# A change to a kernel

A Trainium2 kernel in raw Bass. Each change is traced through the code before it is run; then its result is given, and at the end why.

## The inputs

The reference program's inputs, by name, type and shape:

~~~text
x: float32 [1, 1024, 128]
ctx_1024: float32 [1, 6404, 128]
g_xattn: float32 [1]
g_ffn: float32 [1]
L0_xattn_Wq: float32 [128, 128]
L0_xattn_Wkv: float32 [16, 128]
L0_xattn_Wc: float32 [128, 128]
L0_ffn_rW1: float32 [128, 512]
L0_ffn_rb1: float32 [512]
L0_ffn_rW2: float32 [512, 512]
L0_ffn_rb2: float32 [512]
L0_ffn_rW3: float32 [512, 8]
L0_ffn_rb3: float32 [8]
L0_ffn_eW1: float32 [8, 128, 512]
L0_ffn_eb1: float32 [8, 512]
L0_ffn_eW2: float32 [8, 512, 128]
L0_ffn_eb2: float32 [8, 128]
~~~

## The kernel

This version passes the check below. Parts that the changes do not touch are left out, as marked.

~~~python
from contextlib import ExitStack
import concourse.bass as bass
from concourse import mybir
F32 = mybir.dt.float32
F32R = mybir.dt.float32r
BF16 = mybir.dt.bfloat16
U32 = mybir.dt.uint32
ALU = mybir.AluOpType
ACT = mybir.ActivationFunctionType
AX = mybir.AxisListType
P = 128
D = 128
TOK = 1024
NT = TOK // P
M = 6404
PAIRS = M // 2
NKV = -(-PAIRS // P)
TAIL = PAIRS - (NKV - 1) * P
H, DH = 16, 8
HALF = 512
NL = TOK // HALF
SCALE = 1.0 / (DH ** 0.5)
EPS = 1e-5
HID = 4 * D
KH = HID // P
E, TOPK = 8, 2
CAP = int(TOK / E * 1.25)
SLOTS = E * CAP
NS = SLOTS // P
NG, GH = 4, 4
RS = 32
W = 256
NQ = TOK // W
TQ = W // P
HB = HALF // W
NCH = 8
CH_ENDS = [2 * -(-PAIRS * (c + 1) // (2 * NCH)) for c in range(NCH)]
CHUNKS = [(0 if c == 0 else CH_ENDS[c - 1], CH_ENDS[c]) for c in range(NCH)]
CHUNK = max(e - b for b, e in CHUNKS)
MID = CHUNKS[NCH // 2][0]
NKG = -(-PAIRS // HALF)
LOWEST = -3.0e38
SEARCHED = NT - 2
STEP = CHUNKS[1][1] - CHUNKS[1][0]
LEAD = 5
FAR = 16384.0
def program(nc, x, ctx_mem, g_xattn, g_ffn, Wq, Wkv, Wc, rW1, rb1, rW2, rb2, rW3, rb3, eW1, eb1, eW2, eb2, out):
    kv = ctx_mem.rearrange("a m d -> (a m) d")
    kv_pairs = ctx_mem.rearrange("a (r two) d -> (a r) (two d)", two=2)
    xf = x.rearrange("a l d -> (a l) d")
    outf = out.rearrange("a l d -> (a l) d")
    with ExitStack() as stack:
        def sb(name, shape, dt=F32):
            return stack.enter_context(nc.sbuf_tensor(name, shape, dt))
        def sem(name):
            return stack.enter_context(nc.semaphore(name))
        ps = stack.enter_context(nc.psum_tensor("ps", [P, 8 * HALF], F32))
        def bank(b, n=1):
            return ps[:, b * HALF:(b + n) * HALF]
        ident = sb("ident", [P, P])
# ... lines 61 to 64 left out
        C_WQ, C_WC, C_WKV, C_B, C_ROW = 0, 128, 256, 272, 320
# ... lines 66 to 76 left out
        rw1_sb = sb("rw1_sb", [P, HID])
        rw2_sb = sb("rw2_sb", [P, KH, HID])
        rw3_sb = sb("rw3_sb", [P, KH, RS])
        fold = sb("fold", [P, E])
        ew1_sb = sb("ew1_sb", [P, E, HID])
        ew2_sb = sb("ew2_sb", [P, E, KH, D])
# ... lines 83 to 86 left out
        def sba(name, shape, dt=F32):
            return attention.enter_context(nc.sbuf_tensor(name, shape, dt))
        kv_nat = sba("kv_nat", [P, NKV, 2, D])
        shared = sba("shared", [P, 4 * PAIRS], F32R)
# ... lines 91 to 98 left out
        kd_blk = sba("kd_blk", [P, GH, HALF], F32R)
        q_rows = sba("q_rows", [P, NG, TOK], F32R)
        with ExitStack() as early:
            gain = early.enter_context(nc.sbuf_tensor("gain", [P, 3, CHUNK], F32))
            q_nat = early.enter_context(nc.sbuf_tensor("q_nat", [P, NT, D], F32))
            sel_hi = early.enter_context(nc.sbuf_tensor("sel_hi", [P, H, RS], F32R))
            sel_lo = early.enter_context(nc.sbuf_tensor("sel_lo", [P, H, RS], F32R))
            pick_p = early.enter_context(nc.sbuf_tensor("pick_p", [P, NT, P], BF16))
        k_blk = sba("k_blk", [P, GH, TOK], F32R)
# ... lines 108 to 131 left out
        first = sba("first", [P, NT + 1], BF16)
# ... lines 133 to 154 left out
        k_one = sba("k_one", [P, 1])
        v_ext = sba("v_ext", [P, NT, RS])
        mx = sba("mx", [P, NT, H])
        nm_hi = shared[0:H, 0:TOK]
        nm_lo = shared[0:H, TOK:2 * TOK]
        kd_a = shared[:, 2 * TOK:2 * TOK + HALF]
        chosen = kd_blk[:].bitcast(F32)[:, 0:2, 0:CHUNK]
        m_rows = [nc.dram_tensor(f"m_rows{i}", [P * NCH, CHUNK], F32) for i in range(SEARCHED)]
        kv_flat = kv_nat[:].rearrange("p t two d -> p (t two d)")
        m_all = (kv_flat[:, 0:PAIRS], kv_flat[:, PAIRS:2 * PAIRS])
        probs = [s[:, 0:GH * W].rearrange("p (j l) -> p j l", j=GH)
                 for s in (kv_flat, kv_flat[:, GH * W:], kv_flat[:, 20 * W:], id_row)]
        av = kv_flat[:, 8 * W:16 * W].rearrange("p (a g l) -> p a g l", a=2, g=NG)
        mem = kv_flat[:, 16 * W:16 * W + TOK].rearrange("p (t d) -> p t d", t=NT)
        memT = kv_flat[:, 16 * W + TOK:16 * W + 2 * TOK]
        k_dense = kv_flat[:, 0:TOK]
        kd_dense = kv_flat[:, TOK:TOK + HALF]
        memT_d = kv_flat[:, 16 * W + 2 * TOK:16 * W + 2 * TOK + HALF]
        rise = kv_flat[:, 16 * W:16 * W + 4 * HALF].rearrange("p (b k) -> p b k", b=4)
        rden = sba("rden", [P, H])
        att = sba("att", [P, D])
        attT = sba("attT", [P, P])
        attention.close()
        routed = sb("routed", [P, NS, D])
        dT = sb("dT", [P, SLOTS])
        hh = sb("hh", [P, 2, KH, CAP])
        eoT = sb("eoT", [P, SLOTS])
        with ExitStack() as hidden:
            h1 = hidden.enter_context(nc.sbuf_tensor("h1", [P, KH, TOK], F32))
            h2 = hidden.enter_context(nc.sbuf_tensor("h2", [P, KH, TOK], F32))
# ... lines 185 to 222 left out
        xn_rows = nc.dram_tensor("xn_rows", [TOK, D], F32)
# ... lines 224 to 238 left out
        s_first = sem("first_ready"); s_slot = sem("slots_product"); s_pk = sem("picks_ready")
        s_rows = sem("rows_product"); s_count = sem("row_count_ready"); s_idxc = sem("row_list_ready")
        s_mem = [sem(f"mem_gathered{j}") for j in range(4)]
        s_mT = sem("mem_transposed"); s_mTs = sem("memT_copied"); s_mkv = sem("mkv_product")
        s_ka = sem("keys_rounded"); s_kb = sem("key_blocks01_ready"); s_kdn = sem("keys_dense"); s_kb_act = sem("key_block2_ready"); s_kb_pool = sem("key_block3_ready"); s_kdd = sem("key_differences_dense"); s_kdb_act = sem("key_difference_block2"); s_kdb_pool = sem("key_difference_block3"); s_vp = sem("values_product"); s_vx = sem("weighted_values_ready"); s_md = sem("memT_differences"); s_kdp = sem("key_differences_product"); s_kda = sem("key_differences_rounded"); s_kdb = sem("key_difference_blocks"); s_p1d = sem("rises_product"); s_p1r = sem("rises_ready")
        s_p1 = sem("logits_for_max_ready"); s_p1u = sem("logits_for_max_used")
        s_nmrow = [sem(f"minus_max_row{L}") for L in range(NQ)]
        s_lg = sem("logits_ready"); s_ex = sem("probs_ready"); s_avd = sem("av_done"); s_avc = sem("av_copied")
        s_avT = sem("av_transposed"); s_att = sem("att_ready"); s_attT = sem("att_transposed"); s_attTs = sem("attT_copied")
        s_wc = sem("projected"); s_x1 = sem("x1_ready")
        s_dve = sem("dve_step"); s_dveb = sem("dve_attention_step"); s_pool = sem("pool_step")
        s_h1 = sem("h1_products"); s_h1s = sem("h1_ready"); s_h2 = sem("h2_products"); s_h2s = sem("h2_ready")
        s_rz = sem("router_columns_zeroed"); s_rp = sem("router_chunk_products"); s_rps = sem("router_chunks_copied"); s_fold = sem("fold_ready")
# ... lines 252 to 261 left out
        KV_PIECE = 5
# ... lines 263 to 266 left out
        def item_of(e, k):
            return KH * e + k + turned_for[e].stop
        def item_of_turn(t):
            e = next(e for e in range(E) if t in turned_for[e])
            return KH * e + t
        combine_at = lambda i: ((0, 1, 2, 7)[i // 2] * HALF + (i % 2) * 2 * D)
        def turned_by(c):
            return 2 * -(-CHUNKS[c][1] // HALF)
        def turns_at(c):
            upto = [4, 6, 8, 10, 11, 13, 2 * NKG, 2 * NKG]
            return range(upto[c - 1], upto[c])
        def max_jobs(T):
            jobs, together = [], 2 if T <= 4 else 1
            for i in range(NT):
                h, mine = 0, []
                while h < H:
                    w = together if i < TQ or i == TQ and len(mine) <= LEAD else 1
                    mine.append((i, (h // GH, h % GH, h % GH + w)))
                    h += w
                if i:
                    mine.insert(1, (i - 1, None))
                jobs += mine
            return jobs + [(NT - 1, None)]
        def opening_of(T):
            return max_turns(T)[0] + LEAD
        def by_rise(T, m):
            return max_jobs(T)[m][1] is not None and m < opening_of(T)
        def places(T, m):
            return 4 if m < opening_of(T) else 3 if T <= 4 else 2
        def job_bank(T, m):
            return m % places(T, m) * (1 if m >= opening_of(T) and T <= 4 else 2)
        def logit_banks(T):
            return (3, 4, 5) if T <= 4 else (4, 5)
        def weighed_at(T, u):
            b = 3 if T == 3 else 2
            return range(u - b, u) if u and u % b == 0 and u <= NQ * NG * T else range(0)
        def rises_before(T, m):
            return sum(by_rise(T, k) for k in range(m))
        def max_turns(T):
            jobs = max_jobs(T)
            return [jobs.index((TQ * (q + 1) - 1, None)) + 1 for q in range(NQ)]
        def jobs_at(T, step):
            first, last = opening_of(T), (NQ - 1) * NG * T - 2
            def upto(x):
                return first + -(-(len(max_jobs(T)) - first) * min(x + 1, last) // last)
            return range(0 if step < 0 else upto(step - 1), upto(step))
        HIDDEN_AT = {0: [(1, 0)], 1: [(1, 1), (1, 2)], 2: [(1, 3)], 4: [(2, 0)], 6: [(2, 1)], 8: [(2, 2)]}
        def by_count(eng, emit):
            with eng.register("rows_" + str(eng.engine).split(".")[-1]) as reg:
                eng.wait_ge(s_count, 1)
                eng.reg_load(reg, n_rows[0:1, 0:1])
                n = eng.snap(reg, min_val=1, max_val=TOK)
                with eng.If(n <= 3 * P):
                    emit(3)
                with eng.Else():
                    with eng.If(n <= 4 * P):
                        emit(4)
                    with eng.Else():
                        emit(NT)
        @block.sync
        def _(sp):
# ... lines 328 to 335 left out
                         kv_pairs[(NKV - 1) * P:PAIRS, :]).then_inc(s_kv[5], 16)
            for i in range(SEARCHED):
                for c in range(NCH):
                    sp.wait_ge(s_scu, i * NCH + c + 1)
                    sp.dma_start(m_rows[i].rearrange("(p c) k -> p c k", c=NCH)[:, c, :],
                                 m_all[i % 2][:, c * STEP:c * STEP + CHUNK]).then_inc(s_mst[i], 16)
            def minus_max_rows(T):
                for q, done in enumerate(max_turns(T)):
                    sp.wait_ge(s_p1u, done)
                    cols = slice(q * W, (q + 1) * W)
                    for r, src in ((3 * DH, nm_hi), (3 * DH + 1, nm_lo)):
                        sp.dma_start(q_rows[r:P:RS, :, cols].bitcast(F32), src[:, cols].bitcast(F32)
                                     ).then_inc(s_nmrow[q], 16)
                    if q == 0:
                        sp.dma_start(rw1_sb[:], rW1).then_inc(s_w, 16)
                        sp.dma_start(rw2_sb[:], rW2.rearrange("(k p) n -> p k n", p=P)).then_inc(s_w, 16)
                        sp.wait_ge(s_rz, 1)
                        sp.dma_start(rw3_sb[:, :, 0:E], rW3.rearrange("(k p) n -> p k n", p=P)).then_inc(s_w, 16)
                        sp.dma_start(ew1_sb[:], eW1.rearrange("e c h -> c e h")).then_inc(s_w, 16)
                    if q == 1:
                        sp.dma_start(ew2_sb[:], eW2.rearrange("e (k p) c -> p e k c", p=P)).then_inc(s_w, 16)
            by_count(sp, minus_max_rows)
            for half in range(NL):
                sp.wait_ge(s_xn, NT + 4 * (half + 1))
                sp.dma_start(xn_rows[half * HALF:(half + 1) * HALF, :].rearrange("(t p) d -> p t d", p=P),
                             xn[:, 4 * half:4 * half + 4, :]).then_inc(s_xst, 16)
            for c in range(NT // 2):
                sp.wait_ge(s_fin, 2 * c + 2)
                sp.dma_start(outf[2 * c * P:2 * (c + 1) * P, :].rearrange("(t p) d -> p t d", p=P),
                             fin[:, 2 * c:2 * c + 2, :]).then_inc(s_out, 16)
            sp.wait_ge(s_out, 16 * NT // 2)
        @block.gpsimd
        def _(pool):
            n = [0]
            def link(ins):
                n[0] += 1
                ins.then_inc(s_pool, 1)
                pool.wait_ge(s_pool, n[0])
# ... lines 374 to 380 left out
            for half in range(NL):
                pool.wait_ge(s_ve, half + 1)
                t = slice(4 * half, 4 * half + 4)
                pool.tensor_tensor(rstd[:, t], var_eps[:, t], minus_half[:, t], ALU.pow).then_inc(s_rstd, 1)
            pool.memset(rw3_sb[:], 0.0).then_inc(s_rz, 1)
            pool.wait_ge(s_xn, NT // 2)
            for j in range(6):
                pool.wait_ge(s_kv[j], 16)
                r, tiles = (P, slice(j * KV_PIECE, (j + 1) * KV_PIECE)) if j < 5 else (TAIL, slice(NKV - 1, NKV))
                pool.tensor_tensor(kv_nat[0:r, tiles, 1, :], kv_nat[0:r, tiles, 1, :], kv_nat[0:r, tiles, 0, :],
                                   ALU.subtract).then_inc(s_kd, 1)
            link(pool.iota(iota8_i[:], pattern=[[1, E]], base=0, channel_multiplier=0))
            pool.tensor_copy(iota8[:], iota8_i[:]).then_inc(s_const, 1)
# ... lines 394 to 419 left out
            def gather_chunk(i):
                b2 = i % 2
                pool.wait_ge(s_cr, i + 1)
                pool.wait_ge(s_mst[i], 16 * NCH)
                pool.indirect_dma_start(out=chosen[:, b2, :], out_offset=None, in_=m_rows[i][:, :],
                                        in_offset=bass.IndirectOffsetOnAxis(ap=chunk_row[:, b2:b2 + 1], axis=0)
                                        ).then_inc(s_ch[b2], 16)
            def gather_pair(i):
                b2 = i % 2
                pool.wait_ge(s_at, i + 1)
                pool.indirect_dma_start(out=pair[:, b2, :], out_offset=None, in_=kv_pairs,
                                        in_offset=bass.IndirectOffsetOnAxis(ap=at[:, b2:b2 + 1], axis=0)
                                        ).then_inc(s_pair[b2], 16)
            def products_of(i):
                b2 = i % 2
                pool.wait_ge(s_pair[b2], 16 * (i // 2 + 1))
                link(pool.tensor_tensor(pair[:, b2, D:], pair[:, b2, D:], pair[:, b2, 0:D], ALU.subtract))
                pool.wait_ge(s_qn, i // 4 + 1)
                pool.tensor_tensor(pair[:, b2, 0:D], pair[:, b2, D:], q_nat[:, i, :], ALU.mult).then_inc(s_dots, 1)
            def index_of(i):
                link(pool.tensor_copy(at_f[:], at[:, i % 2:i % 2 + 1]))
                pool.wait_ge(s_dot, i + 1)
                link(pool.tensor_scalar(odd[:], dot[:, i % 2:i % 2 + 1], 0.0, None, ALU.is_gt))
                link(pool.tensor_scalar(idxf[:, i:i + 1], at_f[:], 2.0, odd[:, 0:1], ALU.mult, ALU.add))
                if i:
                    pool.wait_ge(s_row, i)
                pool.tensor_scalar(diag[:], ident[:], idxf[:, i:i + 1], None, ALU.mult).then_inc(s_diag, 1)
            def own_row(i):
                pool.wait_ge(s_rowc, i + 1)
                if i:
                    pool.wait_ge(s_hits, i)
                pool.tensor_tensor(own[:], id_row[:, i * P:(i + 1) * P], not_earlier[:], ALU.add).then_inc(s_own, 1)
            def first_of(i):
                pool.wait_ge(s_hits, i + 1)
                link(pool.tensor_tensor(hits_a[:, i:i + 1], hits_a[:, i:i + 1], hits_b[:, i:i + 1], ALU.add))
                link(pool.tensor_scalar(first[:, i:i + 1], hits_a[:, i:i + 1], 0.0, None, ALU.is_equal))
                pool.tensor_tensor(seen_f[:, i + 1:i + 2], seen_f[:, i:i + 1], first[:, i:i + 1], ALU.add
                                   ).then_inc(s_first, 1)
                pool.wait_ge(s_first, i + 1)
# ... lines 459 to 526 left out
        def _(act):
# ... lines 528 to 539 left out
            def round_kv(jobs):
                for k in jobs:
                    g, part = divmod(k, 2)
                    act.wait_ge(s_kvT, k + 1)
                    cols = slice(g * HALF, min((g + 1) * HALF, PAIRS))
                    act.copy(kvt_hi[part][:, cols], ps[:, (6 + part) * HALF:(6 + part) * HALF + cols.stop - cols.start]
                             ).then_inc(s_khi, 1)
            def copy_turned(half):
                act.wait_ge(s_xT, half + 1)
                act.copy(xnT[:, half * HALF:(half + 1) * HALF], bank(q_bank[half])).then_inc(s_xTs, 1)
            def round_q(half):
                act.wait_ge(s_qp, half + 1)
                act.copy(q_hi[:, half * HALF:(half + 1) * HALF], bank(q_bank[half])).then_inc(s_qhi, 1)
            def copy_q_nat(half):
                act.wait_ge(s_qnp, half + 1)
                act.copy(q_nat[:, 4 * half:4 * half + 4, :], bank(6).rearrange("p (t e) -> p t e", t=4)).then_inc(s_qn, 1)
# ... lines 556 to 560 left out
            def index_row(i):
                act.wait_ge(s_row, i + 1)
                act.copy(id_row[:, i * P:(i + 1) * P], ps[:, 6 * HALF:6 * HALF + P]).then_inc(s_rowc, 1)
            def side_jobs(i):
                g, half = (i - 1) // NL, (i - 1) % NL
                act.wait_ge(s_q4, i)
                act.copy(q_rows[:, g, half * HALF:(half + 1) * HALF], bank(7)).then_inc(s_qa, 1)
# ... lines 568 to 604 left out
            def hidden_rows(layer, half, k):
                src, done, to, c = ((s_h1, s_h1s, h1, C_B + E * KH) if layer == 1 else
                                    (s_h2, s_h2s, h2, C_B + E * KH + KH))
                n = KH * half + k
                act.wait_ge(src, n + 1)
                act.activation(to[:, k, half * HALF:(half + 1) * HALF], bank(n % 4), ACT.Relu,
                               bias=consts[:, c + k:c + k + 1]).then_inc(done, 1)
            def attention_act(T):
                act.wait_ge(s_rows, 1)
                act.activation(k_blk[:, :, 0:T * P], id_row[:, 0:T * P].unsqueeze(1).broadcast_to([P, GH, T * P]),
                               ACT.Identity, scale=0.0).then_inc(s_kz, 1)
                block2 = slice(2 * RS, 3 * RS)
                def key_block(t):
                    c = slice(t * P, (t + 1) * P)
                    act.wait_ge(s_kdn, t + 1)
                    act.copy(k_blk[block2, 2, c], k_dense[block2, c]).then_inc(s_kb_act, 1)
                act.wait_ge(s_kz, 1)
                for t in range(T + 1):
# ... lines 623 to 625 left out
                    if t:
# ... lines 627 to 630 left out
                        act.activation(k_a[:, (t - 1) % 2, :], ps[:, b * HALF:b * HALF + P], ACT.Identity,
                                       scale=k_sgn[:, 0:1], bias=k_one[:, 0:1]).then_inc(s_ka, 1)
                    if t >= 2:
                        key_block(t - 2)
                act.wait_ge(s_kdp, 1)
                act.activation(kd_a[:, 0:T * P // 2], ps[:, 0:T * P // 2], ACT.Identity, scale=k_sgn[:, 0:1]
                               ).then_inc(s_kda, 1)
                key_block(T - 1)
                act.wait_ge(s_kdd, 1)
                act.copy(kd_blk[block2, 2, 0:T * P // 2], kd_dense[block2, 0:T * P // 2]).then_inc(s_kdb_act, 1)
                steps, n = NG * T, 0
                def rise_of(m):
                    if by_rise(T, m):
                        act.wait_ge(s_p1d, rises_before(T, m) + 1)
                        w = (2 if T <= 4 else 1) * T * P // 2
                        b = (job_bank(T, m) + 1) * HALF
                        act.activation(rise[:, m % 4, 0:w], ps[:, b:b + w], ACT.Relu).then_inc(s_p1r, 1)
                for m in jobs_at(T, -1):
                    rise_of(m)
                def copy_av(group):
                    q, g = divmod(group, NG)
                    act.wait_ge(s_avd, (group + 1) * T)
                    if q >= 2:
                        act.wait_ge(s_avT, TQ * (q - 1))
                    act.copy(av[:, q % 2, g, :], ps[:, 6 * HALF:6 * HALF + W]).then_inc(s_avc, 1)
                for period in range(1, NQ + 2):
                    for s in range(steps):
# ... lines 658 to 660 left out
                        if period >= 2 and s >= 3 and (s - 3) % 4 == 0 and (s - 3) // 4 < TQ:
                            act.wait_ge(s_attT, TQ * (period - 2) + (s - 3) // 4 + 1)
                            act.copy(attT[:], ps[:, 7 * HALF:7 * HALF + P]).then_inc(s_attTs, 1)
                        take = jobs_at(T, (period - 1) * steps + s) if period <= NQ else ()
                        if period <= NQ:
                            u = (period - 1) * steps + s
                            if u >= len(probs):
                                act.wait_ge(s_avd, u - len(probs) + 1)
                            for b in range(GH // HB):
                                act.wait_ge(s_lg, n + 1)
                                act.activation(probs[u % len(probs)][:, b * HB:(b + 1) * HB, :], bank(logit_banks(T)[n % len(logit_banks(T))]), ACT.Exp,
                                               scale=SCALE).then_inc(s_ex, 1)
                                n += 1
                                for m in (take[(len(take) + 1) // 2:] if b else take[:(len(take) + 1) // 2]):
# ... lines 675 to 713 left out
        def _(dve):
            n = [0]
            def link(ins):
                n[0] += 1
                ins.then_inc(s_dve, 1)
                dve.wait_ge(s_dve, n[0])
            def normalise(src, tiles, phase):
                dve.wait_ge(s_rstd, phase)
                for i in tiles:
                    dve.tensor_scalar(xn[:, i, :], src[:, i, :], mv[:, i, 0:1], rstd[:, i:i + 1],
                                      ALU.subtract, ALU.mult).then_inc(s_xn, 1)
# ... lines 725 to 738 left out
            def kvt_lows(jobs):
                for k in jobs:
                    g, part = divmod(k, 2)
                    dve.wait_ge(s_khi, k + 1)
                    cols = slice(g * HALF, min((g + 1) * HALF, PAIRS))
                    dve.tensor_tensor(kvt_lo[part][:, cols], ps[:, (6 + part) * HALF:(6 + part) * HALF + cols.stop - cols.start],
                                      kvt_hi[part][:, cols], ALU.subtract).then_inc(s_klo, 1)
            def low_q(half):
                dve.wait_ge(s_qhi, half + 1)
                cols = slice(half * HALF, (half + 1) * HALF)
                dve.tensor_tensor(q_lo[:, cols], bank(q_bank[half]), q_hi[:, cols], ALU.subtract).then_inc(s_qlo, 1)
# ... lines 750 to 752 left out
            def dot_of(i):
                dve.wait_ge(s_dots, i + 1)
                dve.tensor_reduce(dot[:, i % 2:i % 2 + 1], pair[:, i % 2, 0:D], AX.X, ALU.add).then_inc(s_dot, 1)
            def hits_of(i):
                if i:
                    dve.wait_ge(s_diag, i + 1)
                    dve.wait_ge(s_rowc, i)
                    dve.wait_ge(s_hits, i)
                    dve.tensor_scalar(junk[:, P:P + i * P], id_row[:, 0:i * P], idxf[:, i:i + 1], 0.0, ALU.is_equal,
                                      ALU.add, accum_out=hits_a[:, i:i + 1])
                dve.wait_ge(s_own, i + 1)
                dve.tensor_scalar(junk[:, 0:P], own[:], idxf[:, i:i + 1], 0.0, ALU.is_equal, ALU.add,
                                  accum_out=hits_b[:, i:i + 1]).then_inc(s_hits, 1)
            def best_of(i, c):
                if i < SEARCHED:
                    return best[:, i % 2, 0, c:c + 1]
                return best[:, i % 2, 1 + c // 4, c % 4:c % 4 + 1]
            def find_in_chunk(i):
                b2 = i % 2
                dve.wait_ge(s_ch[b2], 16 * (i // 2 + 1))
                link(dve.max_index(at8[:, b2, 0, :], best8[:, b2, 0, :], chosen[:, b2, :]))
                dve.scalar_tensor_tensor(out=at[:, b2:b2 + 1], in0=chunk8[:, b2, 0:1], scalar=float(STEP),
                                         in1=at8[:, b2, 0, 0:1], op0=ALU.mult, op1=ALU.add).then_inc(s_at, 1)
# ... lines 776 to 871 left out
            def attention_dve(T):
                n = [0]
                def link(ins):
                    n[0] += 1
                    ins.then_inc(s_dveb, 1)
                    dve.wait_ge(s_dveb, n[0])
                for t in range(T):
# ... lines 879 to 881 left out
                    dve.tensor_scalar(junk[:], id_row[:], row_f[:, t:t + 1], 0.0, ALU.is_equal, ALU.add,
                                      accum_out=uses[:, t:t + 1]).then_inc(s_dveb, 1)
                dve.wait_ge(s_dveb, n[0])
                link(dve.tensor_tensor(weight_v[:, 0:T], uses[:, 0:T], row_c[:, 2, 0:T], ALU.mult))
# ... lines 886 to 904 left out
                dve.tensor_tensor(v_ext[:, 0:T, 0:DH], ps[:, 4 * HALF:4 * HALF + T * DH].rearrange("p (t d) -> p t d", t=T),
                                  weight_v[:, 0:T].unsqueeze(2).broadcast_to([P, T, DH]), ALU.mult).then_inc(s_vx, 1)
                dve.wait_ge(s_kda, 1)
                dve.scalar_tensor_tensor(out=kd_dense[:, 0:hk], in0=ps[:, 0:hk], scalar=k_low[:, 0:1],
                                         in1=kd_a[:, 0:hk].bitcast(F32), op0=ALU.mult, op1=ALU.add).then_inc(s_kdd, 1)
                dve.wait_ge(s_kdd, 1)
                for j in range(2):
                    r = slice(RS * j, RS * (j + 1))
                    last = dve.tensor_copy(kd_blk[r, j, 0:hk], kd_dense[r, 0:hk])
                last.then_inc(s_kdb, 1)
                jobs, steps = max_jobs(T), NG * T
                hu = 2 if T <= 4 else 1
                def max_job(m):
                    i, unit = jobs[m]
                    dve.wait_ge(s_p1, m + 1)
                    if unit is not None and by_rise(T, m):
                        dve.wait_ge(s_p1r, rises_before(T, m) + 1)
                        g, j0, j1 = unit
                        for j in range(j0, j1):
                            b, k = job_bank(T, m) * HALF + (j - j0) * hk, slice((j - j0) * hk, (j - j0 + 1) * hk)
                            last = dve.tensor_tensor_reduce(out=rise[:, m % 4, k], in0=ps[:, b:b + hk],
                                                            in1=rise[:, m % 4, k], scale=1.0, scalar=LOWEST,
                                                            op0=ALU.add, op1=ALU.max,
                                                            accum_out=mx[:, i, NG * j + g:NG * j + g + 1])
                        last.then_inc(s_p1u, 1)
                    elif unit is not None:
                        g, j0, j1 = unit
                        b = job_bank(T, m) * HALF
                        sc, to = ps[:, b:b + T * P], mx[:, i, NG * j0 + g:NG * j0 + g + 1]
                        dve.tensor_reduce(to, sc, AX.X, ALU.max).then_inc(s_p1u, 1)
                    else:
                        c = slice(i * P, (i + 1) * P)
                        mt = ps[0:H, job_bank(T, m) * HALF:job_bank(T, m) * HALF + P]
                        link(dve.tensor_scalar(nm_hi[:, c], mt, -1.0, None, ALU.mult))
                        dve.scalar_tensor_tensor(out=nm_lo[:, c], in0=mt, scalar=-1.0, in1=nm_hi[:, c].bitcast(F32),
                                                 op0=ALU.mult, op1=ALU.subtract).then_inc(s_p1u, 1)
                for m in jobs_at(T, -1):
                    max_job(m)
                for period in range(1, NQ + 2):
                    for s in range(steps):
                        if period >= 2 and s >= 2 and s % 2 == 0 and (s - 2) // 4 < TQ:
# ... lines 946 to 953 left out
                            else:
# ... lines 955 to 961 left out
                                if i % 4 == 3:
                                    t = slice(i - 3, i + 1)
                                    dve.tensor_scalar(var_eps[:, t], mv[:, t, 1], EPS, None, ALU.add).then_inc(s_ve, 1)
                        if period == NQ and s == 1:
                            normalise(x1, range(4), NL + 1)
# ... lines 967 to 1076 left out
            def out_rows(c):
                t, b = slice(2 * c, 2 * c + 2), combine_at(2 * c)
                low = ps[:, b:b + HALF].rearrange("p (t k d) -> p t k d", t=2, k=2)[:, :, 1, :]
                dve.wait_ge(s_acc, c + 1)
                dve.tensor_tensor(fin[:, t, :], low, acc[:, t, :], ALU.add).then_inc(s_fin, 2)
# ... lines 1082 to 1090 left out
        def _(pe):
# ... lines 1092 to 1109 left out
            def turn_x(half):
                pe.wait_ge(s_xn, 4 * (half + 1))
                for t in range(4):
                    last = pe.transpose(ps[:, q_bank[half] * HALF + t * P:q_bank[half] * HALF + (t + 1) * P],
                                        xn[:, 4 * half + t, :], ident[:])
                last.then_inc(s_xT, 1)
            def project_q(half):
                pe.wait_ge(s_xTs, half + 1)
                pe.matmul(bank(q_bank[half]), consts[:, C_WQ:C_WQ + D], xnT[:, half * HALF:(half + 1) * HALF],
                          start=True, stop=True).then_inc(s_qp, 1)
            def project_q_nat(half):
                pe.wait_ge(s_qlo, half + 1)
                for t in range(4):
                    last = pe.matmul(ps[:, 6 * HALF + t * P:6 * HALF + (t + 1) * P],
                                     xnT[:, half * HALF + t * P:half * HALF + (t + 1) * P], consts[:, C_WQ:C_WQ + D],
                                     start=True, stop=True)
                last.then_inc(s_qnp, 1)
# ... lines 1127 to 1135 left out
            def small_operands():
                pe.wait_ge(s_const, 2)
                pe.wait_ge(s_small, 16 * 9)
                pe.wait_ge(s_klo, 2 * NKG)
                pe.transpose(ps[:, b7 + C_WC:b7 + C_WC + D], wc_nat[:], ident[:])
                pe.transpose(ps[:, b7 + C_WKV:b7 + C_WKV + 2 * DH], wkv_nat[:], ident[0:2 * DH, 0:2 * DH])
                nb = E * KH + 2 * KH + E
                pe.transpose(ps[:, b7 + C_B:b7 + C_B + nb], bias_nat[:], ident[0:nb, 0:nb])
                pe.matmul(ps[:, b7 + C_ROW:b7 + C_ROW + 10], ones[0:1, :], row10[:], start=True, stop=True
                          ).then_inc(s_cT, 1)
            def keep_clock(b, n, some):
                for _ in range(n):
                    pe.matmul(bank(b), some[:], some[:].unsqueeze(1).broadcast_to([P, 4, P]), start=True, stop=True)
            def index_row(i):
                pe.wait_ge(s_diag, i + 1)
                if i:
                    pe.wait_ge(s_rowc, i)
                else:
                    pe.wait_ge(s_qn, NL)
                pe.matmul(ps[:, 6 * HALF:6 * HALF + P], ones[:], diag[:], start=True, stop=True).then_inc(s_row, 1)
            def side_jobs(i):
                g, half = (i - 1) // NL, (i - 1) % NL
                heads, cols = slice(GH * g, GH * (g + 1)), slice(half * HALF, (half + 1) * HALF)
                pe.wait_ge(s_cs, 7)
                pe.wait_ge(s_qlo, half + 1)
                if i >= 2:
                    pe.wait_ge(s_qa, i - 1)
                pe.matmul(bank(7), sel_hi[:, heads, :].rearrange("p j r -> p (j r)"), q_hi[:, cols], start=True, stop=False)
                pe.matmul(bank(7), sel_lo[:, heads, :].rearrange("p j r -> p (j r)"), q_lo[:, cols], start=False, stop=True
                          ).then_inc(s_q4, 1)
# ... lines 1166 to 1232 left out
            def turn_xn(half):
                pe.wait_ge(s_xn, NT + 4 * (half + 1))
                for t in range(4):
                    last = pe.transpose(ps[:, (4 + half) * HALF + t * P:(4 + half) * HALF + (t + 1) * P],
                                        xn[:, 4 * half + t, :], ident[:])
                last.then_inc(s_xT, 1)
            def attention_pe(T):
# ... lines 1240 to 1274 left out
                def weigh(u):
                    group, t = divmod(u, T)
                    pe.wait_ge(s_ex, (GH // HB) * (u + 1))
                    if t == 0 and group:
                        pe.wait_ge(s_avc, group)
                    for j in range(GH):
                        last = pe.matmul(ps[RS * j:RS * (j + 1), 6 * HALF:6 * HALF + W], v_ext[:, t, :],
                                         probs[u % len(probs)][:, j, :], start=(t == 0), stop=(t == T - 1),
                                         skip_group_check=True)
                    last.then_inc(s_avd, 1)
                def max_job(m):
                    i, unit = jobs[m]
                    opening, ahead = opening_of(T), places(T, m)
                    if m < opening:
                        if m >= ahead:
                            pe.wait_ge(s_p1u, m - ahead + 1)
                    else:
                        pe.wait_ge(s_p1u, max(opening, m - ahead + 1))
                    if unit is None:
                        pe.wait_ge(s_p1u, m if m == len(jobs) - 1 else m - 1)
                        pe.transpose(ps[0:H, job_bank(T, m) * HALF:job_bank(T, m) * HALF + P], mx[:, i, :], ident[:]
                                     ).then_inc(s_p1, 1)
                        return
                    g, j0, j1 = unit
                    if by_rise(T, m):
                        for b, keys, done in ((job_bank(T, m) + 1, kd_blk, s_p1d), (job_bank(T, m), k_blk, s_p1)):
                            o = ps[:, b * HALF:b * HALF + hu * hk].rearrange("p (j k) -> p j k", j=hu)
                            pe.matmul(o, q_rows[:, g, i * P:(i + 1) * P], keys[:, j0:j1, 0:hk], start=True, stop=True
                                      ).then_inc(done, 1)
                        return
                    for j in range(j0, j1):
                        for c in range(0, T * P, HALF):
                            w = min(HALF, T * P - c)
                            b = job_bank(T, m) + c // HALF
                            last = pe.matmul(ps[:, b * HALF:b * HALF + w], q_rows[:, g, i * P:(i + 1) * P],
                                             k_blk[:, j, c:c + w], start=True, stop=True)
                    last.then_inc(s_p1, 1)
                for m in jobs_at(T, -1):
                    max_job(m)
                for period in range(1, NQ + 2):
                    for s in range(steps):
                        take = jobs_at(T, (period - 1) * steps + s) if period <= NQ else ()
                        if period <= NQ:
                            q = period - 1
                            g, t = divmod(s, T)
                            if s == 0:
                                pe.wait_ge(s_nmrow[q], 32)
                            if period == 1 and s == 0:
                                pe.wait_ge(s_p1u, len(jobs_at(T, -1)))
                            for b in range(GH // HB):
                                if n >= len(logit_banks(T)):
                                    pe.wait_ge(s_ex, n - len(logit_banks(T)) + 1)
                                for j in range(b * HB, (b + 1) * HB):
                                    col = logit_banks(T)[n % len(logit_banks(T))] * HALF + (j - b * HB) * W
# ... lines 1329 to 1337 left out
                        if period == NQ + 1 and s == 0:
                            turn_xn(0)
                            pe.wait_ge(s_w, 16 * 5)
                            pe.wait_ge(s_p1u, len(jobs))
                            pe.wait_ge(s_nmrow[NQ - 1], 32)
                            pe.wait_ge(s_xTs, NL + 1)
                        if period >= 2 and s >= 1 and (s - 1) // 4 < TQ:
                            i = TQ * (period - 2) + (s - 1) // 4
                            part = (s - 1) % 4
                            if part == 0:
                                pe.wait_ge(s_avc, NG * (period - 1))
                                if i:
                                    pe.wait_ge(s_x1, i)
# ... lines 1351 to 1354 left out
                            elif part == 1:
                                pe.wait_ge(s_att, i + 1)
                                pe.transpose(ps[:, b7:b7 + P], att[:], ident[:]).then_inc(s_attT, 1)
                            elif part == 2:
                                pe.wait_ge(s_attTs, i + 1)
# ... lines 1360 to 1370 left out
            def router_chunks(half):
                pe.wait_ge(s_h2s, KH * (half + 1))
                for c in range(KH):
                    last = pe.matmul(ps[RS * c:RS * (c + 1), (4 + half) * HALF:(5 + half) * HALF], rw3_sb[:, c, :],
                                     h2[:, c, half * HALF:(half + 1) * HALF], start=True, stop=True,
                                     skip_group_check=True)
                last.then_inc(s_rp, 1)
            def router_logits(half):
                pe.wait_ge(s_fold, 1)
                for i in range(4 * half, 4 * half + 4):
                    if i % 2 == 0:
                        pe.wait_ge(s_rps, i // 2 + 1)
                    o = (6 + half) * HALF + (i % 4) * E
                    pe.matmul(ps[:, o:o + E], router_parts[:, i * P:(i + 1) * P], fold[:], start=True, stop=True
                              ).then_inc(s_r, 1)
# ... lines 1386 to 1407 left out
            def slot_free(item):
                if item >= 2:
                    before = item - 2
                    e = next(e for e in range(E) if before < KH * (e + 1) + turned_for[e].stop)
                    first = KH * e + turned_for[e].start
                    if before - first < len(turned_for[e]):
                        pe.wait_ge(s_dTs, turned_for[e].start + before - first + 1)
                    else:
                        pe.wait_ge(s_e1s, before - turned_for[e].stop + 1)
            def turn_routed(e):
                for t in turned_for[e]:
                    pe.wait_ge(s_rt[t], 16)
                    slot_free(item_of_turn(t))
                    b = (3 + item_of_turn(t) % 2) * HALF
                    pe.transpose(ps[:, b:b + P], routed[:, t, :], ident[:]).then_inc(s_dT, 1)
# ... lines 1423 to 1469 left out
_INS = ['x', 'ctx_1024', 'g_xattn', 'g_ffn', 'L0_xattn_Wq', 'L0_xattn_Wkv', 'L0_xattn_Wc', 'L0_ffn_rW1', 'L0_ffn_rb1',
        'L0_ffn_rW2', 'L0_ffn_rb2', 'L0_ffn_rW3', 'L0_ffn_rb3', 'L0_ffn_eW1', 'L0_ffn_eb1', 'L0_ffn_eW2', 'L0_ffn_eb2']
def kernel(**inputs):
# ... lines 1473 to 1478 left out
    for name in _INS:
        a = _np.ascontiguousarray(inputs[name])
        arrays[f"in_{name}_dram"] = a
        args.append(nc.dram_tensor(f"in_{name}_dram", a.shape, _mybir.dt.from_np(a.dtype), kind="ExternalInput").ap())
    args.append(nc.dram_tensor("out_0_dram", (1, TOK, D), _mybir.dt.float32, kind="ExternalOutput").ap())
# ... lines 1484 to 1487 left out
~~~

## The check

Each version is built for the chip and then run in the instruction-level simulator with its race detector on. The run must end, and the outputs must be finite and agree with the reference within bounds. A version can fail by a data race, a semaphore race, a deadlock, NaN or inf, wrong values, a read of memory that it has not written, or a refusal by the build. The simulator fills memory that was never written with NaN and refuses most reads of bytes that still belong to an earlier tile.

## Change 1, to the kernel above

~~~diff
--- before.py
+++ after.py
@@ -42,7 +42,7 @@
 LOWEST = -3.0e38
 SEARCHED = NT - 2
 STEP = CHUNKS[1][1] - CHUNKS[1][0]
-LEAD = 5
+LEAD = 4
 FAR = 16384.0
 def program(nc, x, ctx_mem, g_xattn, g_ffn, Wq, Wkv, Wc, rW1, rb1, rW2, rb2, rW3, rb3, eW1, eb1, eW2, eb2, out):
     kv = ctx_mem.rearrange("a m d -> (a m) d")
@@ -158,6 +158,8 @@
         nm_hi = shared[0:H, 0:TOK]
         nm_lo = shared[0:H, TOK:2 * TOK]
         kd_a = shared[:, 2 * TOK:2 * TOK + HALF]
+        nmg_hi = shared[0:GH, 3 * TOK:4 * TOK]
+        nmg_lo = shared[0:GH, 4 * TOK:5 * TOK]
         chosen = kd_blk[:].bitcast(F32)[:, 0:2, 0:CHUNK]
         m_rows = [nc.dram_tensor(f"m_rows{i}", [P * NCH, CHUNK], F32) for i in range(SEARCHED)]
         kv_flat = kv_nat[:].rearrange("p t two d -> p (t two d)")
@@ -171,6 +173,7 @@
         kd_dense = kv_flat[:, TOK:TOK + HALF]
         memT_d = kv_flat[:, 16 * W + 2 * TOK:16 * W + 2 * TOK + HALF]
         rise = kv_flat[:, 16 * W:16 * W + 4 * HALF].rearrange("p (b k) -> p b k", b=4)
+        rise_1 = kv_flat[:, 16 * W:16 * W + 3 * W].rearrange("p (b k) -> p b k", b=3)
         rden = sba("rden", [P, H])
         att = sba("att", [P, D])
         attT = sba("attT", [P, P])
@@ -242,6 +245,7 @@
         s_mT = sem("mem_transposed"); s_mTs = sem("memT_copied"); s_mkv = sem("mkv_product")
         s_ka = sem("keys_rounded"); s_kb = sem("key_blocks01_ready"); s_kdn = sem("keys_dense"); s_kb_act = sem("key_block2_ready"); s_kb_pool = sem("key_block3_ready"); s_kdd = sem("key_differences_dense"); s_kdb_act = sem("key_difference_block2"); s_kdb_pool = sem("key_difference_block3"); s_vp = sem("values_product"); s_vx = sem("weighted_values_ready"); s_md = sem("memT_differences"); s_kdp = sem("key_differences_product"); s_kda = sem("key_differences_rounded"); s_kdb = sem("key_difference_blocks"); s_p1d = sem("rises_product"); s_p1r = sem("rises_ready")
         s_p1 = sem("logits_for_max_ready"); s_p1u = sem("logits_for_max_used")
+        s_nmgroup = [sem(f"minus_max_row_of_group{g}") for g in range(NG)]
         s_nmrow = [sem(f"minus_max_row{L}") for L in range(NQ)]
         s_lg = sem("logits_ready"); s_ex = sem("probs_ready"); s_avd = sem("av_done"); s_avc = sem("av_copied")
         s_avT = sem("av_transposed"); s_att = sem("att_ready"); s_attT = sem("att_transposed"); s_attTs = sem("attT_copied")
@@ -276,21 +280,37 @@
             upto = [4, 6, 8, 10, 11, 13, 2 * NKG, 2 * NKG]
             return range(upto[c - 1], upto[c])
         def max_jobs(T):
-            jobs, together = [], 2 if T <= 4 else 1
-            for i in range(NT):
-                h, mine = 0, []
-                while h < H:
-                    w = together if i < TQ or i == TQ and len(mine) <= LEAD else 1
-                    mine.append((i, (h // GH, h % GH, h % GH + w)))
-                    h += w
-                if i:
-                    mine.insert(1, (i - 1, None))
-                jobs += mine
+            jobs, turn, mine, together = [], None, 0, 2 if T <= 4 else 1
+            units = [(i, g, j) for g in range(NG) for i in range(TQ) for j in range(GH)]
+            units += [(i, g, j) for i in range(TQ, NT) for g in range(NG) for j in range(GH)]
+            first = 0
+            while units:
+                i, g, j = units[0]
+                key = -1 - g if i < TQ else i
+                w = together if first == 0 or len(jobs) < first + LEAD else 1
+                if jobs and key != owner:
+                    turn, mine = owner, 0
+                owner = key
+                jobs.append((i, (g, j, j + w)))
+                units, mine = units[w:], mine + 1
+                if turn is not None and mine == (1 if key == -2 else 2):
+                    jobs.append((turn, None))
+                    first = first or len(jobs)
+                    turn = None
             return jobs + [(NT - 1, None)]
+        def done_for(T, m):
+            jobs = max_jobs(T)
+            i = jobs[m][0]
+            mine = [k for k, (tile, unit) in enumerate(jobs) if unit is not None and
+                    (tile == i if i >= 0 else tile < TQ and unit[0] == -1 - i)]
+            return max(mine) + 1
+        def group_turns(T):
+            return [max_jobs(T).index((-1 - g, None)) + 1 for g in range(NG)]
         def opening_of(T):
-            return max_turns(T)[0] + LEAD
+            return group_turns(T)[0] + LEAD
         def by_rise(T, m):
-            return max_jobs(T)[m][1] is not None and m < opening_of(T)
+            i, unit = max_jobs(T)[m]
+            return unit is not None and (m < opening_of(T) or T <= 4 and (i < TQ or (GH * unit[0] + unit[1]) % 3 == 2))
         def places(T, m):
             return 4 if m < opening_of(T) else 3 if T <= 4 else 2
         def job_bank(T, m):
@@ -304,7 +324,7 @@
             return sum(by_rise(T, k) for k in range(m))
         def max_turns(T):
             jobs = max_jobs(T)
-            return [jobs.index((TQ * (q + 1) - 1, None)) + 1 for q in range(NQ)]
+            return {q: jobs.index((TQ * (q + 1) - 1, None)) + 1 for q in range(1, NQ)}
         def jobs_at(T, step):
             first, last = opening_of(T), (NQ - 1) * NG * T - 2
             def upto(x):
@@ -339,21 +359,30 @@
                     sp.wait_ge(s_scu, i * NCH + c + 1)
                     sp.dma_start(m_rows[i].rearrange("(p c) k -> p c k", c=NCH)[:, c, :],
                                  m_all[i % 2][:, c * STEP:c * STEP + CHUNK]).then_inc(s_mst[i], 16)
+            def load_weights(q):
+                if q == 0:
+                    sp.dma_start(rw1_sb[:], rW1).then_inc(s_w, 16)
+                    sp.dma_start(rw2_sb[:], rW2.rearrange("(k p) n -> p k n", p=P)).then_inc(s_w, 16)
+                    sp.wait_ge(s_rz, 1)
+                    sp.dma_start(rw3_sb[:, :, 0:E], rW3.rearrange("(k p) n -> p k n", p=P)).then_inc(s_w, 16)
+                if q == 1:
+                    sp.dma_start(ew1_sb[:], eW1.rearrange("e c h -> c e h")).then_inc(s_w, 16)
+                if q == 2:
+                    sp.dma_start(ew2_sb[:], eW2.rearrange("e (k p) c -> p e k c", p=P)).then_inc(s_w, 16)
             def minus_max_rows(T):
-                for q, done in enumerate(max_turns(T)):
+                for g, done in enumerate(group_turns(T)):
+                    sp.wait_ge(s_p1u, done)
+                    for r, src in ((3 * DH, nmg_hi), (3 * DH + 1, nmg_lo)):
+                        sp.dma_start(q_rows[r:P:RS, g, 0:W].bitcast(F32), src[:, g * W:(g + 1) * W].bitcast(F32)
+                                     ).then_inc(s_nmgroup[g], 16)
+                load_weights(0)
+                for q, done in max_turns(T).items():
                     sp.wait_ge(s_p1u, done)
                     cols = slice(q * W, (q + 1) * W)
                     for r, src in ((3 * DH, nm_hi), (3 * DH + 1, nm_lo)):
                         sp.dma_start(q_rows[r:P:RS, :, cols].bitcast(F32), src[:, cols].bitcast(F32)
                                      ).then_inc(s_nmrow[q], 16)
-                    if q == 0:
-                        sp.dma_start(rw1_sb[:], rW1).then_inc(s_w, 16)
-                        sp.dma_start(rw2_sb[:], rW2.rearrange("(k p) n -> p k n", p=P)).then_inc(s_w, 16)
-                        sp.wait_ge(s_rz, 1)
-                        sp.dma_start(rw3_sb[:, :, 0:E], rW3.rearrange("(k p) n -> p k n", p=P)).then_inc(s_w, 16)
-                        sp.dma_start(ew1_sb[:], eW1.rearrange("e c h -> c e h")).then_inc(s_w, 16)
-                    if q == 1:
-                        sp.dma_start(ew2_sb[:], eW2.rearrange("e (k p) c -> p e k c", p=P)).then_inc(s_w, 16)
+                    load_weights(q)
             by_count(sp, minus_max_rows)
             for half in range(NL):
                 sp.wait_ge(s_xn, NT + 4 * (half + 1))
@@ -640,11 +669,15 @@
                 act.copy(kd_blk[block2, 2, 0:T * P // 2], kd_dense[block2, 0:T * P // 2]).then_inc(s_kdb_act, 1)
                 steps, n = NG * T, 0
                 def rise_of(m):
-                    if by_rise(T, m):
+                    if by_rise(T, m) and m < opening_of(T):
                         act.wait_ge(s_p1d, rises_before(T, m) + 1)
                         w = (2 if T <= 4 else 1) * T * P // 2
                         b = (job_bank(T, m) + 1) * HALF
                         act.activation(rise[:, m % 4, 0:w], ps[:, b:b + w], ACT.Relu).then_inc(s_p1r, 1)
+                    elif by_rise(T, m):
+                        act.wait_ge(s_p1, m + 1)
+                        w, b = T * P // 2, job_bank(T, m) * HALF
+                        act.activation(rise_1[:, m % 3, 0:w], ps[:, b:b + w], ACT.Relu).then_inc(s_p1r, 1)
                 for m in jobs_at(T, -1):
                     rise_of(m)
                 def copy_av(group):
@@ -917,7 +950,14 @@
                 def max_job(m):
                     i, unit = jobs[m]
                     dve.wait_ge(s_p1, m + 1)
-                    if unit is not None and by_rise(T, m):
+                    if unit is not None and by_rise(T, m) and m >= opening_of(T):
+                        dve.wait_ge(s_p1r, rises_before(T, m) + 1)
+                        g, j0, j1 = unit
+                        b = job_bank(T, m) * HALF + hk
+                        dve.tensor_tensor_reduce(out=rise_1[:, m % 3, 0:hk], in0=ps[:, b:b + hk], in1=rise_1[:, m % 3, 0:hk],
+                                                 scale=1.0, scalar=LOWEST, op0=ALU.add, op1=ALU.max,
+                                                 accum_out=mx[:, i, NG * j0 + g:NG * j0 + g + 1]).then_inc(s_p1u, 1)
+                    elif unit is not None and by_rise(T, m):
                         dve.wait_ge(s_p1r, rises_before(T, m) + 1)
                         g, j0, j1 = unit
                         for j in range(j0, j1):
@@ -932,6 +972,12 @@
                         b = job_bank(T, m) * HALF
                         sc, to = ps[:, b:b + T * P], mx[:, i, NG * j0 + g:NG * j0 + g + 1]
                         dve.tensor_reduce(to, sc, AX.X, ALU.max).then_inc(s_p1u, 1)
+                    elif i < 0:
+                        c, b = slice((-1 - i) * W, -i * W), job_bank(T, m) * HALF
+                        link(dve.tensor_scalar(nmg_hi[:, c], ps[0:GH, b:b + W], -1.0, None, ALU.mult))
+                        dve.scalar_tensor_tensor(out=nmg_lo[:, c], in0=ps[0:GH, b:b + W], scalar=-1.0,
+                                                 in1=nmg_hi[:, c].bitcast(F32), op0=ALU.mult, op1=ALU.subtract
+                                                 ).then_inc(s_p1u, 1)
                     else:
                         c = slice(i * P, (i + 1) * P)
                         mt = ps[0:H, job_bank(T, m) * HALF:job_bank(T, m) * HALF + P]
@@ -1291,11 +1337,25 @@
                     else:
                         pe.wait_ge(s_p1u, max(opening, m - ahead + 1))
                     if unit is None:
-                        pe.wait_ge(s_p1u, m if m == len(jobs) - 1 else m - 1)
+                        pe.wait_ge(s_p1u, done_for(T, m))
+                        if i < 0:
+                            b = job_bank(T, m) * HALF
+                            for k in range(TQ):
+                                mine = mx[:, k, :].rearrange("p (j g) -> p j g", j=GH)[:, :, -1 - i]
+                                last = pe.transpose(ps[0:GH, b + k * P:b + (k + 1) * P], mine, ident[:])
+                            last.then_inc(s_p1, 1)
+                            return
                         pe.transpose(ps[0:H, job_bank(T, m) * HALF:job_bank(T, m) * HALF + P], mx[:, i, :], ident[:]
                                      ).then_inc(s_p1, 1)
                         return
                     g, j0, j1 = unit
+                    if by_rise(T, m) and m >= opening:
+                        b = job_bank(T, m) * HALF
+                        for k, keys in enumerate((kd_blk, k_blk)):
+                            last = pe.matmul(ps[:, b + k * hk:b + (k + 1) * hk], q_rows[:, g, i * P:(i + 1) * P],
+                                             keys[:, j0, 0:hk], start=True, stop=True)
+                        last.then_inc(s_p1, 1)
+                        return
                     if by_rise(T, m):
                         for b, keys, done in ((job_bank(T, m) + 1, kd_blk, s_p1d), (job_bank(T, m), k_blk, s_p1)):
                             o = ps[:, b * HALF:b * HALF + hu * hk].rearrange("p (j k) -> p j k", j=hu)
@@ -1317,7 +1377,9 @@
                         if period <= NQ:
                             q = period - 1
                             g, t = divmod(s, T)
-                            if s == 0:
+                            if q == 0 and t == 0:
+                                pe.wait_ge(s_nmgroup[g], 32)
+                            elif s == 0:
                                 pe.wait_ge(s_nmrow[q], 32)
                             if period == 1 and s == 0:
                                 pe.wait_ge(s_p1u, len(jobs_at(T, -1)))
~~~

### Trace

1. The diff, hunk by hunk.
 - `LEAD` goes from 5 to 4.
 - New views `nmg_hi` (shared columns 3072:4096) and `nmg_lo` (4096:5120), on 4 partitions.
 - New view `rise_1`, `kv_flat` 4096:4864, as 3 slots of 256.
 - Four new semaphores `s_nmgroup`.
 - `max_jobs` is rebuilt: tiles 0 and 1 go group by group, with turns numbered -1..-4. `done_for` and `group_turns` are new; `opening_of`, `by_rise` and `max_turns` change. `jobs_at` stays.
 - SP sends minus-max rows per group for q=0 and per q for 1..3; the weight loads move.
 - ACT `rise_of` and DVE `max_job` get a one-bank rise form; DVE gets a group-turn form.
 - PE `max_job` gets both forms and waits on `done_for`.
 - The PE logits wait becomes `s_nmgroup[g]` for q=0, otherwise `s_nmrow[q]`.

2. `max_jobs(4)` by hand (together=2). Group 0 gives jobs 0..3, then job 4 is (0,(1,0,2)) and job 5 is (-1,None), so `first`=6. Jobs 6,7,8 finish group 1 and job 9 is (0,(2,0,2)). Then `len(jobs) < 10` fails and w=1. Job 10 is a unit and 11 is (-2,None); 12..16 are units; 17,18 units, 19 (-3,None), 20..25 units. Tile 2: 26,27, 28 (-4,None), 29..42. Tile 3: 43,44, 45 (2,None), 46..59. Tile 4: 60,61, 62 (3,None). Each later tile takes 17 jobs, and the last is 128 (7,None), so there are 129 jobs. Units check: 9 double jobs carry 18, 110 single ones remain, and 9+110+10 turns = 129. `opening_of` = 6+4 = 10, exactly where the doubles end.

3. Are the new bytes safe? `nmg_*` ends at 5120 of 12808 columns and misses `nm_hi`, `nm_lo` (0:2048) and `kd_a` (2048:2560). `rise_1` ends at 4864; `probs[2]` starts at 5120 and `av` ends at 4096. Job m reuses the slot of m-3, and PE issues m only after `max(opening, m - ahead + 1)`, which is at least m-2, so DVE has finished m-3. Closed by that wait. Other users of `shared` may sit in left-out lines.

4. Is PSUM safe in the one-bank rise? Both products fit: hk is at most 256, so 2*hk is at most 512 columns. The Trainium skill's PSUM page says `first_mm` clears bits and not data, so the second start=True product leaves the first one's values. ACT reads the bank first, DVE waits `s_p1r`, and PE rewrites it after `s_p1u`. ACT and DVE therefore do not meet in the bank.

5. Group turn: `mx` viewed as (j g) at fixed g gives 4 columns, transposed to [4,128] twice. `done_for(4,5)`=4 covers jobs 0..3. The slice for i=-1 is 0:256 and for i=-4 is 768:1024. The DMA target `q_rows[r:P:RS, g, 0:W]` is 4 partitions by 256, matching its source. Two DMAs give 32, the value PE waits for. This holds.

6. Can PE pass the group waits in period 1? Each needs turns issued at earlier steps. For T=4, `first`=10 and `last`=3*16-2=46, so `upto(x)`=10+ceil(119*(x+1)/46). Before step 4, upto(3)=21 against 12 needed. Before step 8, upto(7)=31 against 20. Before step 12, upto(11)=42 against 29. All three are covered.

7. Does the same hold at the start of period 2? There q=1, s=0, and `elif s == 0: pe.wait_ge(s_nmrow[q], 32)` applies. `s_nmrow[1]` is raised only by SP's DMAs after `sp.wait_ge(s_p1u, done)`, with `done` = index of (3,None) + 1 = 63. Each job raises `s_p1u` once, on DVE, after that job's `s_p1` from PE. PE has by then issued the opening and the `take` ranges of steps 0..15: upto(15)=10+ceil(119*16/46)=10+42=52. So jobs 0..51 are issued and `s_p1u` can reach at most 52. The range of step 16 is used only after the wait. SP stays below 63, `s_nmrow[1]` stays 0, and PE never gets to job 52.

8. Is the count faulty? The old list is the test. Tile 0 has 8 jobs, tile 1 has 9, tile 2 has 11 (6 doubles, 4 singles, one turn), later tiles 17. The turn of tile 1 is index 18, so opening = 19+5 = 24; the total is 28+85+1 = 114. The turn of tile 3 is index 46, so 47 are needed. upto(15)=24+ceil(90*16/46)=24+32=56, which is enough. For q=2, 81 are needed and upto(31)=87. The old schedule fits; the new list doubles fewer units and starts from 10, which puts it 11 jobs behind.

9. Do other branches escape? T=3: last=34, and period 2 starts after step 11, with upto(11)=10+ceil(119*12/34)=10+42=52 against 63. T=8: group 0 is 0..7, turn -1 is 9, opening 14, 138 jobs in all. Turns -2, -3, -4 are 19, 28, 37; tile 2 ends at 51, tile 3 at 68, and (3,None) is 71, so 72 are needed. upto(31)=14+ceil(124*32/94)=14+43=57. Every branch falls short.

10. Left-out lines: part of the body of the PE logits loop and the call of ACT's av copy are not printed, so whether the new ACT-to-DVE dependence adds another cycle cannot be told. PE's printed `take` is formed by `jobs_at` and bounds the jobs per step; nothing printed issues later jobs early.

11. The weight loads still raise `s_w` five times, matching `16 * 5`, but `ew1` and `ew2` now sit behind the q=1 and q=2 waits. PE is already stuck by then. Partial waits on `s_w` elsewhere are not visible.

12. Weighing: the memory and bank changes close. The wait on `s_nmrow[1]` at the start of period 2 cannot be met, since 63 finished jobs are required while only 52 have been issued (57 of 72 for T=8). It does not depend on timing. The forecast is a hang in which PE waits on SP's DMA, SP on DVE's count, and DVE on PE's next job.

Verdict before the run: it deadlocks (chance of passing: 3 in 100).

### Result

The version deadlocked.

~~~text
DeadlockException: Deadlock detected!
simulate(): machine quiescent with 21 timeline(s) still parked — deadlock:
  core 0 I-1222: parked on SemWait { wait: SyncWait { sync_type: semaphore, id: 194, ant_name: Some("logits_ready"), wait_mode: sem_ge_imm, wait_value: Some(25), wait_reg: None }, receive_overhead_ns: 8 }
  core 0 I-179: parked on SemWait { wait: SyncWait { sync_type: semaphore, id: 185, ant_name: Some("logits_for_max_used"), wait_mode: sem_ge_imm, wait_value: Some(63), wait_reg: None }, receive_overhead_ns: 0 }
  core 0 I-3647: parked on SemWait { wait: SyncWait { sync_type: semaphore, id: 184, ant_name: Some("logits_for_max_ready"), wait_mode: sem_ge_imm, wait_value: Some(53), wait_reg: None }, receive_overhead_ns: 11 }
  core 0 I-6126: parked on SemWait { wait: SyncWait { sync_type: semaphore, id: 191, ant_name: Some("minus_max_row1"), wait_mode: sem_ge_imm, wait_value: Some(32), wait_reg: None }, receive_overhead_ns: 12 }
  core 0 I-717: parked on SemWait { wait: SyncWait { sync_type: semaphore, id: 114, ant_name: Some("variance_ready"), wait_mode: sem_ge_imm, wait_value: Some(3), wait_reg: None }, receive_overhead_ns: 35 }
[cut]
~~~

## Trying a fix

Step 9 found it for T=3: SP waits for `logits_for_max_used` 63, DVE for `logits_for_max_ready` 53, PE for `minus_max_row1` 32, ACT for `logits_ready` 25. The rebuilt `max_jobs` outgrew `jobs_at`, whose divisor `last` must shrink for every branch. The printed message is cut.

~~~diff
--- before.py
+++ after.py
@@ -327,5 +327,5 @@
             return {q: jobs.index((TQ * (q + 1) - 1, None)) + 1 for q in range(1, NQ)}
         def jobs_at(T, step):
-            first, last = opening_of(T), (NQ - 1) * NG * T - 2
+            first, last = opening_of(T), (NQ - 2) * NG * T + 2
             def upto(x):
                 return first + -(-(len(max_jobs(T)) - first) * min(x + 1, last) // last)
~~~

With `last` 26, 34 and 66, the jobs issued before period 2 are 65, 66 and 75 for T=3, 4 and 8, against 63, 63 and 72 needed; period 3 needs 97, 97 and 106 and gets 120, 122 and 135. All engines share `jobs_at`, so their orders agree. The denser steps could block if the left-out PE loop splits `take` unlike ACT, and a hidden fault in later periods may show. Both seem less likely than a pass. Chance of passing: 77 in 100.

The patched version passed the check.

The pass confirms that a steeper even spread ends the hang in the simulator for the branch that ran; the patched version was not run on a chip. It cures the fault and adds no wait. It gives up slack: the T=3 jobs fill 26 steps, not 34. In the forecast, "All engines share `jobs_at`" is too wide: printed calls stand on PE and ACT, on DVE only for the opening, and SP has none.

## Why change 1 failed

The deciding rule comes from the code: a wait must be met without work that its waiter issues only after it. Before the change, more doubled jobs and a later opening kept the even spread ahead of each turn; for T = 8, which doubles no jobs, it was the later opening alone. The Trainium skill's page on debugging hangs names unsatisfiable semaphore waits as a cause of hangs, so a chip would very likely hang too; not run.

The trace in hindsight. Step 7 decided it, and step 9 gave the branch that ran.

Step 8's old list recounts to 114 jobs, opening 24, 47 needed and 56 issued for T = 4.

Step 7's claim that the range of step 16 comes after the wait follows from the printed order of PE's lines, unless a left-out line issues later jobs by itself; the printed waits show that none did in the branch that ran. Step 10's doubt about a further cycle and the memory and bank checks of steps 3 and 4 are settled, for the simulator and that branch only, by the patched version passing with those lines unchanged.

To carry over. When a change reorders a job list that another function spreads over steps, compute for each branch how many jobs have been issued at each consumer's wait, and compare that with the index of the job that feeds it plus one.
